# A change to a kernel

A Trainium2 kernel in raw Bass. Each change is traced through the code before it is run; then its result is given, and at the end why.

## The inputs

From the reference program:

~~~python
kernel_name = 'mk_conv_seq_d2_conv_nhwc128_r2_6e53fd'
~~~

The reference program's inputs, by name, type and shape:

~~~text
x: float32 [1, 256, 256, 64]
L0_conv_mask: float32 [1, 256, 256]
L0_conv_ln_w: float32 [64]
L0_conv_ln_b: float32 [64]
L0_conv_W_ap: float32 [64, 64]
L0_conv_b_ap: float32 [64]
L0_conv_W_ag: float32 [64, 64]
L0_conv_b_ag: float32 [64]
L0_conv_W_bp: float32 [64, 64]
L0_conv_b_bp: float32 [64]
L0_conv_W_bg: float32 [64, 64]
L0_conv_b_bg: float32 [64]
L0_conv_W_z: float32 [64, 64]
L0_conv_b_z: float32 [64]
L1_conv_ln1_w: float32 [64]
L1_conv_ln1_b: float32 [64]
L1_conv_left1: float32 [64, 64]
L1_conv_left2: float32 [64, 64]
L1_conv_right1: float32 [64, 64]
L1_conv_right2: float32 [64, 64]
L1_conv_ln2_w: float32 [64]
L1_conv_ln2_b: float32 [64]
L1_conv_out_w: float32 [64, 64]
L1_conv_gate: float32 [64, 64]
~~~

## The kernel

This version passes the check below. Parts that the changes do not touch are left out, as marked.

~~~python
from contextlib import ExitStack
import concourse.bass as bass
from concourse import mybir
F32 = mybir.dt.float32
BF16 = mybir.dt.bfloat16
ALU = mybir.AluOpType
ACT = mybir.ActivationFunctionType
P = 128
C = 64
N = 256
HALVES = N // P
EPS = 1e-5
ROOT_C = C ** 0.5
# ... lines 14 to 16 left out
COLS = 8
STEPS = P // COLS
GRP = 16
GROUPS = P // GRP
CHUNKS = HALVES * GROUPS
CG = 8
GROUPS_C = C // CG
RING = 4
CHUNK_RING = 4
# ... lines 26 to 36 left out
def chunk_of(k):
# ... lines 38 to 41 left out
    elif k < 6 * CHUNKS:
# ... lines 43 to 51 left out
for _k in range(DIRECT, K_END):
    if _k < 4 * CHUNKS:
        LOAD_OF[_k] = _k
    elif _k < 6 * CHUNKS:
# ... lines 56 to 70 left out
P_LAGS = dict(stats=0, root=0, centre=0, norm=1, turn=1, turn_out=2, mix=2, spread=-1,
              gate=1, gate_out=3, scale=3, load=3, residual=4, store=5, gate_load=-3, project=0, gates=1, make=1)
LATE_Z_LAGS = dict(Z_LAGS, turn_x=4, xt=5, col=5, store=6)
LAGS = {
# ... lines 75 to 84 left out
    "p alone": dict(P_LAGS, centre=1, norm=2, turn=2, turn_out=3, mix=3, spread=0, gate=2, gate_out=3, scale=4,
                    load=3, residual=4, store=5),
}
def schedule():
# ... lines 89 to 113 left out
             [128 + 2 * n, 129 + 2 * n], spill=(1, 0, (n - 20) // 3) if n in (20, 23, 26, 29) else None)
    contraction(4, {}, {2 * n: (1, 1, n) for n in range(4)})
    for n in range(STEPS):
        tick("p with chunks", P_BASE + n, [192 + 2 * n, 193 + 2 * n])
    contraction(5)
    for n in range(STEPS):
        tick("p with chunks", P_BASE + STEPS + n, [224 + 2 * n, 225 + 2 * n])
    contraction(6)
    for n in range(STEPS):
        tick("p in contraction", P_BASE + 2 * STEPS + n, unit=(7, n))
    tick("end")
    for n in range(STEPS):
        tick("p alone", P_BASE + 3 * STEPS + n)
    for _ in range(9):
# ... lines 128 to 134 stand in the diff
    steps, halves, of_half = {}, {}, {}
    for t, (phase, m, hs, _, _) in enumerate(TICKS):
        for stage, lag in LAGS.get(phase, {}).items():
            if stage in ("project", "gates", "make"):
                for h in hs:
                    halves.setdefault((stage, t + lag), []).append(h)
                    of_half[(stage, h)] = t + lag
            elif m is not None:
                steps.setdefault((stage, t + lag), []).append(m)
                of_half[(stage, "step", m)] = t + lag
    return steps, halves, of_half
DUE_STEPS, DUE_HALVES, TICK_OF = due_stages()
for _q in range(3):
    _ahead = next(t for t, tick in enumerate(TICKS) if tick[3] == (_q, UNITS - 4))
# ... lines 149 to 186 left out
    groups, before = 0, {}
# ... lines 188 to 211 left out
def triangle_layers(nc, x, mask, ln_w, ln_b, W_ap, b_ap, W_ag, b_ag, W_bp, b_bp, W_bg, b_bg,
# ... lines 213 to 217 left out
    x1_dram = nc.dram_tensor("x1", [N, N, C], F32).ap()
    spill_dram = [nc.dram_tensor(f"spill{n}", [P, HALVES, C, P], F32).ap() for n in range(2)]
    with ExitStack() as ctx:
        def sb(name, shape, dt=F32):
            return ctx.enter_context(nc.sbuf_tensor(name, shape, dt))
        def sem(name):
            return ctx.enter_context(nc.semaphore(name))
# ... lines 225 to 240 left out
        sig = sb("sig", [P, 2, C, COLS])
# ... lines 242 to 256 left out
        ident = sb("ident", [P, P])
# ... lines 258 to 265 left out
        bz_rows = sb("bz_rows", [P, C], BF16)
        ln2 = sb("ln2", [P, 2])
        c_eps = sb("c_eps", [P, COLS])
        minus_half = sb("minus_half", [P, COLS])
        banks = [ctx.enter_context(nc.psum_tensor(f"bank{n}", [P, 2, 512], F32)) for n in range(2)]
        ps_t = ctx.enter_context(nc.psum_tensor("ps_t", [P, COLS // 2, P], F32))
        ps_w = ctx.enter_context(nc.psum_tensor("ps_w", [P, COLS, C], F32))
        newton_p = ps_w[:, 0:2, :].rearrange("p a c -> p (a c)")[:, 0:8 * COLS].rearrange(
            "p (n s t) -> p n s t", n=4, s=2)
        newton_b = banks[0][:, 0, 0:8 * COLS].rearrange("p (n s t) -> p n s t", n=4, s=2)
        ps_x = ctx.enter_context(nc.psum_tensor("ps_x", [P, 2, COLS, P], BF16))
        ps_g = [ps_x[:, n].bitcast(F32).rearrange("p t c -> p (t c)").rearrange(
            "p (t c) -> p t c", c=C) for n in range(2)]
        first_loaded, loaded = sem("first_loaded"), sem("loaded")
# ... lines 280 to 285 stand in the diff
        chunk_landed = [sem(f"chunk_landed{n}") for n in range(CHUNK_RING)]
        gchunk_landed = [sem(f"gchunk_landed{n}") for n in range(2)]
        gate_spread = sem("gate_spread")
        xt_stored = [sem(f"xt_stored{n}") for n in range(2)]
        col_done = sem("col_done")
        col_stored = [sem(f"col_stored{n}") for n in range(4)]
        spilled = [[sem(f"spilled{n}{kh}") for kh in range(HALVES)] for n in range(2)]
        restored = [sem(f"restored{n}") for n in range(GROUPS_C)]
        stats_done, var_done, rooted = sem("stats_done"), sem("var_done"), sem("rooted")
        newton, rooted_z = sem("newton"), sem("rooted_z")
        centred_v, centred_p = sem("centred_v"), sem("centred_p")
        normed, high_done = sem("normed"), sem("high_done")
        low_v, low_p = sem("low_v"), sem("low_p")
        x_turned, xt_done = sem("x_turned"), sem("xt_done")
        projected, gated, made = sem("projected"), sem("gated"), sem("made")
        masked_p, masked_v = sem("masked_p"), sem("masked_v")
        contracted, quad_done = sem("contracted"), sem("quad_done")
        turned, turned_out = sem("turned"), sem("turned_out")
        mixed, added = sem("mixed"), sem("added")
        gate_mm, gate_sig, scaled, summed = (sem("gate_mm"), sem("gate_sig"), sem("scaled"),
                                             sem("summed"))
        def low_by(m):
            if m < 0:
                return low_v, START
            return low_p if low_on_pool(m) else low_v, START + LOWERED[m]
        def centred_by(m):
            if m < 0:
                return centred_v, START
            return centred_p if centre_on_pool(m) else centred_v, START + CENTRED[m]
# ... lines 315 to 321 stand in the diff
            return xc[:, m % 2]
        def root_of(m):
            if by_newton(m):
                return newton_of(newton_pair(m))[:, 2 + m // 2 % 2, m % 2]
            return rstd[:, m % 2]
        scratch = quad[:, :, :].rearrange("p j c -> p (j c)")
        at = [0]
        def temp(rows, width):
            at[0] += width
            assert at[0] <= P * C
            return scratch[0:rows, at[0] - width:at[0]]
        resident = {q: memory.bitcast(BF16).rearrange("p (g j r) -> p g j r", g=GROUPS, j=P)
                    for q, memory in ((0, operand["lhs"][:, 1].rearrange("p c j -> p (c j)")), (2, scratch))}
        cols_staged = [opair[:, :, :].rearrange("p n k -> p (n k)").bitcast(BF16)]
        cols_staged += [staged[:, n] for n in range(STAGED - 1)]
        OWN_STAGED = Z_LATE
        def sig_both(s):
            return sig[:, s].rearrange("p c t -> p (c t)").rearrange("p (o c t) -> p o c t", o=2, c=C)
# ... lines 340 to 343 left out
        sets = [
# ... lines 345 to 348 left out
        raw = [temp(C, C if s[2] is None else 2 * C) for s in sets]
        scaled_w = [temp(C, C if s[2] is None else 2 * C) for s in sets]
        bias_row = [temp(1, 2 * C) if s[3] is not None else None for s in sets]
        norm_w = [temp(C, 1) for _ in range(2)]
        norm_b = [temp(C, 1) for _ in range(2)]
        fold = temp(C, P)
        put_bias = [temp(C, P) for _ in range(2)]
        bz = temp(P, C)
        bz_rest = [temp(P, C) for _ in range(2)]
        bz_part = [temp(P, C // 2).bitcast(BF16) for _ in range(3)]
        prep_ps = [ps_t[:, 0], banks[0][:, 1, 0:2 * C], ps_t[:, 1], ps_t[:, 2], ps_t[:, 3]]
# ... lines 360 to 371 left out
        def set_loads(n):
            dst, wg, wv, bg, bv, layer = sets[n]
            todo = [(raw[n][:, 0:C], wg)]
            if wv is not None:
                todo.append((raw[n][:, C:2 * C], wv))
            if bg is not None:
                todo += [(bias_row[n][:, 0:C], row(bg)), (bias_row[n][:, C:2 * C], row(bv))]
            return todo
        def norm_loads(n):
            w, b = ((ln_w, ln_b), (ln1_w, ln1_b))[n]
            return [(norm_w[n], column(w)), (norm_b[n], column(b))]
        FIRST_SET, OTHER_SETS = 1, (0, 2, 3, 4)
        first_loads = set_loads(FIRST_SET) + norm_loads(0)
        loads = [(mask_kj[:, :, :], mask[0].rearrange("(h p) j -> p h j", p=P))]
        loads += set_loads(0) + norm_loads(1)
        act_loads = set_loads(2) + set_loads(3) + set_loads(4)
        for n, v in enumerate((ln2_w, ln2_b)):
            act_loads += [(ln2[h * C:(h + 1) * C, n:n + 1], column(v)) for h in range(2)]
        act_loads.append((bz, row(b_z).broadcast_to([P, C])))
# ... lines 391 to 398 stand in the diff
            return columns.rearrange("p (j g r) -> p j g r", g=GROUPS, r=GRP)
        block = ctx.enter_context(nc.Block())
        @block.sync
        def _(sp):
            for s in x_stored:
                sp.sem_inc(s, 16)
            def load_x(m):
                kind, rh, ch, c0 = step(m)
                sp.wait_ge(*centred_by(m - RING))
                if m - RING >= X_BASE:
                    sp.wait_ge(x_stored[m % RING], 16 * ((m - RING - X_BASE) // RING + 2))
                if m == P_BASE:
                    for n in range(RING):
                        sp.wait_ge(x_stored[n], 16 * (4 * STEPS // RING + 1))
                src = x1_dram if kind == "p" else x3
                sp.dma_start(xin[:, m % RING], src[rh * P:(rh + 1) * P, ch * P + c0:ch * P + c0 + COLS, :]
                             ).then_inc(x_landed[m % RING], 16)
            def load_chunk(n):
                layer, _, kind, half, group, other = chunk_of(FIRST_OF[n])
                dst, landed = chunk[:, n % CHUNK_RING], chunk_landed[n % CHUNK_RING]
                if n < DIRECT + 2:
                    sp.wait_ge(projected, after(2 * CHUNKS - 1))
                    for b in range(4):
                        sp.wait_ge(col_stored[b], 16 * (Z_LATE - 2 * STEPS) // 4)
                elif n >= DIRECT + CHUNK_RING:
                    sp.wait_ge(projected, after(2 * LAST_OF[ring_before(n)] + 1))
                q = source_of(n)
                if kind == "row":
                    for b in range(2):
                        sp.wait_ge(xt_stored[b], 16 * (rows_through(STEPS * (q + 1) - 1) // 4))
                    sp.dma_start(dst.rearrange("p (g j r) -> p g j r", g=1, r=GRP),
                                 xt_dram[layer][half, :, group:group + 1, other * P:(other + 1) * P, :]
                                 ).then_inc(landed, 16)
                else:
                    for b in range(4):
                        sp.wait_ge(col_stored[b], 16 * STEPS // 4 * (q - 1))
                    sp.dma_start(dst.rearrange("p (j r) -> p j r", r=P),
                                 xcol_dram[other, :, GRP * group:GRP * (group + 1), :]
                                 ).then_inc(landed, 16)
            def load_gate(m):
                _, rh, ch, c0 = step(m)
                w = (m - P_BASE) // 2
                if w == 0:
                    for b in range(2):
                        sp.wait_ge(xt_stored[b], 16 * (rows_through(P_BASE - 1) // 4))
                if w == CHUNKS:
                    sp.wait_ge(projected, after(2 * K_END - 1))
                sp.wait_ge(gate_spread, after(w - 1 if w < CHUNKS else w - 2))
                sp.dma_start(gchunk_of(w).rearrange("p (g j r) -> p g j r", g=GROUPS, r=GRP),
                             xt_dram[1][rh, :, :, ch * P + c0:ch * P + c0 + GRP, :]
                             ).then_inc(gchunk_landed[w % 2], 16)
            def store_x(m):
                _, rh, ch, c0 = step(m)
                sp.wait_ge(added, after(m - X_BASE))
                sp.dma_start(x1_dram[rh * P:(rh + 1) * P, ch * P + c0:ch * P + c0 + COLS, :],
                             xin[:, m % RING]).then_inc(x_stored[m % RING], 16)
            def store_xt(m):
                kind, rh, ch, c0 = step(m)
                pair = m // 2
                sp.wait_ge(xt_done, after(m))
                sp.dma_start(xt_dram[kind == "x"][rh, :, :, ch * P + c0 - COLS:ch * P + c0 + COLS, :],
                             xt[:, pair % 2]).then_inc(xt_stored[pair % 2], 16)
            def store_cols(m):
                _, rh, _, c0 = step(m)
                sp.wait_ge(col_done, after(m))
                sp.dma_start(xcol_dram[rh, :, c0:c0 + COLS, :],
                             col_buffer(m).rearrange("p (j r) -> p j r", r=P)
                             ).then_inc(col_stored[m % 4], 16)
            def store_out(m):
                _, rh, ch, c0 = step(m)
                sp.wait_ge(summed, after(m - P_BASE))
                sp.dma_start(out3[rh * P:(rh + 1) * P, ch * P + c0:ch * P + c0 + COLS, :],
                             xin[:, m % RING]).then_inc(x_stored[m % RING], 16)
            def spill(layer, kh, part):
                if layer == 0:
                    if kh == 0:
                        sp.wait_ge(masked_p, 2 * C // 4 + C // 16 * (part + 1))
                    else:
                        sp.wait_ge(masked_v, UNITS // 4 * (part + 1))
                else:
                    sp.wait_ge(made, after(2 * (NEEDS[4] - (0 if kh else CHUNKS)) - 1))
                cs = slice(C // 4 * part, C // 4 * (part + 1))
                sp.dma_start(spill_dram[layer][:, kh, cs, :],
                             operand["lhs" if layer == 0 else "rhs"][:, kh, cs, :]
                             ).then_inc(spilled[layer][kh], 16)
            def restore(layer, group):
                q = 2 if layer == 0 else 6
                if group == 0:
                    for kh in range(HALVES):
                        sp.wait_ge(spilled[layer][kh], 16 * 4)
                sp.wait_ge(contracted, after(GROUPS_C * q + group))
                cs = slice(CG * group, CG * (group + 1))
                sp.dma_start(operand["lhs" if layer == 0 else "rhs"][:, :, cs, :],
# ... lines 492 to 505 stand in the diff
                    for dst, src in loads_diag:
                        sp.dma_start(dst, src).then_inc(loaded, 16)
                for m in due("keep", t):
                    store_x(m)
                for m in due("store", t, "zx"):
                    if m % 2 and by_rows(m):
                        store_xt(m)
                    if 2 * STEPS <= m < X_BASE:
                        store_cols(m)
                for m in due("store", t, "p"):
                    store_out(m)
                for n in LOADS_AT.get(t, []):
                    load_chunk(n)
# ... lines 519 to 526 left out
            for n in range(RING):
                sp.wait_ge(x_stored[n], 16 * (1 + 8 * STEPS // RING))
        @block.gpsimd
        def _(pool):
# ... lines 531 to 533 left out
            g.memset(ident[:, :], 0.0).then_inc(idents, 1)
# ... lines 535 to 538 left out
            g.memset(c_eps[:, :], C * EPS).then_inc(idents, 1)
            g.memset(ones_b[:, :], 1.0)
            pool.wait_ge(idents, 2)
            g.affine_select(out=ident[:, :], in_=ident[:, :], compare_op=ALU.not_equal, fill=1.0,
                            base=0, pattern=[[-1, P]], channel_multiplier=1).then_inc(idents, 1)
            chain = [0]
            def link(ins):
                chain[0] += 1
                ins.then_inc(prep_p, 1)
                pool.wait_ge(prep_p, chain[0])
            g.memset(fold, 0.0)
            for put in put_bias:
                g.memset(put, 0.0)
            link(g.memset(bz_rows[:, :], 0.0))
            pool.wait_ge(idents, 3)
            for h in range(2):
                last = g.tensor_scalar(fold[:, h * C + 1:(h + 1) * C], ident[0:C, 1:C], ROOT_C, None, ALU.mult)
            link(last)
# ... lines 557 to 577 stand in the diff
                g.tensor_tensor(part, part, table[:, kh, 0:P].unsqueeze(1).broadcast_to([P, 4, P]),
                                ALU.mult).then_inc(masked_p, 1)
            def root(m):
                if m - 2 >= X_BASE:
                    pool.wait_ge(normed, after(m - 2))
                pool.wait_ge(stats_done, after(m))
                g.tensor_tensor(var[:, m % 2], stats[:, m % 4, :, 2], c_eps[:, :], ALU.add).then_inc(var_done, 1)
                pool.wait_ge(var_done, after(m - X_BASE))
                g.tensor_tensor(rstd[:, m % 2], var[:, m % 2], minus_half[:, :], ALU.pow
                                ).then_inc(rooted, 1)
            def centre(m):
                kind, _, _, c0 = step(m)
                h = m % 2
                pool.wait_ge(stats_done, after(m))
# ... lines 592 to 595 left out
                if m >= LAST_BASE:
                    g.tensor_tensor(xc[:, h].rearrange("p t (g c) -> p t g c", c=CG), quadrant(7)[:, c0:c0 + COLS],
                                    stats[:, m % 4, :, 1:2].unsqueeze(3).broadcast_to([P, COLS, GROUPS_C, CG]),
                                    ALU.subtract).then_inc(centred_p, 1)
                    return
                src, lo = (quadrant(4)[:, c0:c0 + COLS], 0) if kind == "p" else (xin[:, m % RING], 1)
                g.tensor_tensor(xc[:, h, :, lo:], src[:, :, lo:],
                                stats[:, m % 4, :, 1:2].broadcast_to([P, COLS, C - lo]),
                                ALU.subtract).then_inc(centred_p, 1)
            def low(m):
                h = m % 2
                pool.wait_ge(high_done, after(m))
                g.tensor_tensor(split[:, h, :, 1, 1:], xc[:, h, :, 1:], split[:, h, :, 0, 1:],
                                ALU.subtract).then_inc(low_p, 1)
            def add_residual(m):
                pool.wait_ge(scaled, after(m - P_BASE))
                pool.wait_ge(x_landed[m % RING], 16 * (m // RING + 1))
                g.tensor_tensor(xin[:, m % RING], xin[:, m % RING], gt[:, m % 2], ALU.add
                                ).then_inc(summed, 1)
            for t in range(T_END):
                for m in due("low", t):
                    if low_on_pool(m):
                        low(m)
                for n in pool_masks_at(t):
                    mask_operand(n)
                for m in due("centre", t):
                    if centre_on_pool(m):
# ... lines 623 to 630 stand in the diff
        @block.scalar
        def _(act):
            a = nc.scalar
# ... lines 634 to 642 stand in the diff
                a.activation(put_bias[0][:, 0:1], norm_b[0], ACT.Copy)
                a.activation(scaled_w[FIRST_SET], raw[FIRST_SET], ACT.Copy, scale=norm_w[0]).then_inc(prep_a, 1)
# ... lines 645 to 668 stand in the diff
                act.wait_ge(made, after(h - 2))
                if together(h):
                    v = banks[s][:, :, :].rearrange("p b (t o c) -> p o c (b t)", o=2, c=2 * C)
                    a.activation(sig_both(s), v[:, :, 0:C, :], ACT.Sigmoid).then_inc(gated, 1)
                    return
                v = banks[s][:, :, :].rearrange("p b (t c) -> p c (b t)", c=2 * C)
                a.activation(sig[:, s], v[:, 0:C, :], ACT.Sigmoid).then_inc(gated, 1)
            def high(m):
                h = m % 2
                act.wait_ge(normed, after(m))
                act.wait_ge(x_turned, after(m - 2))
                a.activation(split[:, h, :, 0, 1:], normed_of(m)[:, :, 1:], ACT.Copy
                             ).then_inc(high_done, 1)
            def turn_out(m):
                o = m - X_BASE
                act.wait_ge(turned, after(o))
                act.wait_ge(mixed, after(o - pairs_of_buffers(m)))
                if o == 0:
                    act.wait_ge(col_stored[OWN_STAGED % 4], 16 * STEPS // 2)
                if m == PAIRED:
                    act.wait_ge(masked_v, 3 * UNITS)
                if m < P_BASE:
                    a.activation(opair_of(m), ps_t[:, :, :], ACT.Copy).then_inc(turned_out, 1)
                else:
                    a.activation(opair_of(m), ps_t[:, :, :], ACT.Identity, scale=ln2[:, 0:1],
                                 bias=ln2[:, 1:2]).then_inc(turned_out, 1)
            def xt_out(m):
                h, pair, q, c0 = m % 2, m // 2, m // STEPS, step(m)[3]
# ... lines 697 to 703 stand in the diff
                    dst = xt[:, pair % 2, :, COLS * h:COLS * (h + 1), :]
                    if n >= 2:
                        act.wait_ge(xt_stored[pair % 2], 16 * (n // 2))
                a.activation(dst.rearrange("p g j r -> p j g r"),
                             ps_x[:, h].rearrange("p j (g r) -> p j g r", r=GRP), ACT.Copy
                             ).then_inc(xt_done, 1)
            def col_out(m):
                act.wait_ge(x_turned, after(m))
                if m >= OWN_STAGED:
                    if m - STAGED >= OWN_STAGED:
                        act.wait_ge(col_stored[m % 4], 16 * ((m - STAGED - 2 * STEPS) // 4 + 1))
                elif m - 4 >= 2 * STEPS:
                    act.wait_ge(col_stored[m % 4], 16 * ((m - 4 - 2 * STEPS) // 4 + 1))
                else:
                    act.wait_ge(projected, after(m - 4))
                a.activation(col_buffer(m).rearrange("p (j r) -> p j r", r=P), ps_x[:, m % 2], ACT.Copy
                             ).then_inc(col_done, 1)
            def gate_out(m):
# ... lines 722 to 726 left out
                a.activation(gt[:, h], ps_g[h], ACT.Sigmoid).then_inc(gate_sig, 1)
            def spread_gate(m):
# ... lines 729 to 733 left out
                a.activation(by_vector(gspread[w % 2]), by_group(gchunk_of(w)), ACT.Copy).then_inc(gate_spread, 1)
            def fill_quadrant(e):
# ... lines 736 to 742 left out
                src = banks[n % 2][:, :, :].rearrange("p b (c j) -> p (b c) j", j=P)
                if q == 3:
                    dst = quadrant(3)[:, n * CG:(n + 1) * CG]
                    src = src.rearrange("p c (n b) -> p c b n", b=2)
                else:
                    dst = quadrant(7)[:, :, n] if q == 7 else quadrant(q)[:, :, n * CG:(n + 1) * CG]
                    src = src.rearrange("p c j -> p j c")
                a.activation(dst, src, ACT.Copy).then_inc(quad_done, 1)
            for t in range(T_END):
# ... lines 752 to 756 left out
                for m in due("turn_out", t):
                    if m >= LAST_BASE:
                        turn_out(m)
                for m in due("gate_out", t):
                    gate_out(m)
                if unit and unit[1] % 2 and unit[0] not in VECTOR_MASKS:
                    fill_quadrant(GROUPS_C * unit[0] + unit[1] // 2)
                for m in due("col", t):
                    col_out(m)
                for h in due_halves("gates", t):
                    gates(h)
                for m in due("high", t):
                    high(m)
                if t == 0:
# ... lines 771 to 781 stand in the diff
                        turn_out(m)
                for m in due("spread", t):
                    if m % 2 == 0:
                        spread_gate(m)
        @block.vector
        def _(dve):
            v = nc.vector
            for s in (stats_done, rooted_z, centred_v, normed, low_v, made, added, scaled):
                dve.sem_inc(s, START)
            for h in range(2):
                v.memset(split[:, h, :, 0, 0:1], 1.0)
                v.memset(split[:, h, :, 1, 0:1], 0.0)
            dve.wait_ge(idents, 3)
            v.tensor_copy(ident_b[:, :], ident[:, :]).then_inc(basics, 1)
            def keep_first():
# ... lines 797 to 811 stand in the diff
                if first_after_contraction(h):
                    dve.wait_ge(contracted, after(GROUPS_BEFORE[h] - 1))
                if h // 2 == 2 * CHUNKS:
                    dve.wait_ge(spilled[0][0], 16 * 4)
                if h // 2 == 2 * CHUNKS + GROUPS:
                    dve.wait_ge(spilled[0][1], 16 * 4)
                if h // 2 == 6 * CHUNKS:
                    dve.wait_ge(spilled[1][0], 16 * 4)
                if h // 2 == 6 * CHUNKS + GROUPS:
                    dve.wait_ge(spilled[1][1], 16 * 4)
                dve.wait_ge(gated, after(h))
                if h // 2 == 4 * CHUNKS:
                    dve.wait_ge(turned, after(3 * STEPS - 1))
                if together(h):
                    v0 = GRP * group + h % 4 * (COLS // 2)
                    for o, name in enumerate(("lhs", "rhs")):
                        ps = banks[s][:, :, :].rearrange("p b (t o c) -> p o c (b t)", o=2, c=2 * C)
                        last = v.tensor_tensor(operand_of(1, name, other)[:, :, v0:v0 + COLS // 2],
                                               ps[:, o, C:2 * C, :], sig_both(s)[:, o], ALU.mult)
                    last.then_inc(made, 1)
                    return
                dst = operand_of(layer, op, other)[:, :, GRP * group + COLS * s:GRP * group + COLS * (s + 1)]
                ps = banks[s][:, :, :].rearrange("p b (t c) -> p c (b t)", c=2 * C)
                v.tensor_tensor(dst, ps[:, C:2 * C, :], sig[:, s], ALU.mult).then_inc(made, 1)
            def mask_unit(q, u):
# ... lines 837 to 843 stand in the diff
            def statistics(m):
                kind, _, _, c0 = step(m)
                h = m % 2
                dve.wait_ge(*centred_by(m - 4))
                if m - 4 < X_BASE or m - 4 >= LAST_BASE:
                    dve.wait_ge(rooted_z, after(newton_pair(m - 4)))
                elif m - 4 < LAST_BASE:
                    dve.wait_ge(var_done, after(m - 4 - X_BASE))
                if kind == "z":
                    dve.wait_ge(x_landed[m % RING], 16 * (m // RING + 1))
                if kind == "x":
                    dve.wait_ge(added, after(m - X_BASE))
                if kind == "p":
                    dve.wait_ge(quad_done, after(GROUPS_C * (5 + (m - P_BASE) // STEPS) - 1))
                for c in range(0, COLS, 2):
                    if c:
                        root_in_gap()
                    if m >= LAST_BASE:
                        src = quadrant(7)[:, c0 + c:c0 + c + 2].rearrange("p a g c -> p g c a")
                    elif kind == "p":
                        src = quadrant(4)[:, c0 + c:c0 + c + 2].rearrange("p a c -> p c a")
                    else:
                        src = xin[:, m % RING, c:c + 2, :].rearrange("p a c -> p c a")
                    last = v.bn_stats(stats[:, m % 4, c:c + 2, :].rearrange("p a s -> p (a s)"), src)
# ... lines 868 to 920 left out
                                ).then_inc(added, 1)
            def centre(m):
                kind, _, _, c0 = step(m)
                h = m % 2
                if m - 2 >= P_BASE:
                    dve.wait_ge(turned, after(m - X_BASE - 2))
                else:
                    dve.wait_ge(*low_by(m - 2))
                dve.wait_ge(stats_done, after(m))
                src, lo = (quadrant(4)[:, c0:c0 + COLS], 0) if kind == "p" else (xin[:, m % RING], 1)
                v.tensor_tensor(xc[:, h, :, lo:], src[:, :, lo:],
                                stats[:, m % 4, :, 1:2].broadcast_to([P, COLS, C - lo]),
                                ALU.subtract).then_inc(centred_v, 1)
# ... lines 934 to 940 stand in the diff
                                root_of(m).unsqueeze(2).broadcast_to([P, COLS, C - lo]),
                                ALU.mult).then_inc(normed, 1)
            def low(m):
                h = m % 2
                dve.wait_ge(high_done, after(m))
                v.tensor_tensor(split[:, h, :, 1, 1:], normed_of(m)[:, :, 1:], split[:, h, :, 0, 1:],
                                ALU.subtract).then_inc(low_v, 1)
            def scale(m):
                n, h = m - P_BASE, m % 2
                dve.wait_ge(gate_sig, after(n))
                dve.wait_ge(mixed, after(m - X_BASE))
                v.tensor_tensor(gt[:, h], ps_w[:, :, :], gt[:, h], ALU.mult).then_inc(scaled, 1)
            for t in range(T_END):
# ... lines 954 to 978 left out
                for m in due("scale", t):
                    scale(m)
# ... lines 981 to 991 left out
                    while unfinished and unfinished[0][0] == m // 2:
                        root_in_gap()
                    normalise(m)
                    root_in_gap()
                for m in due("centre", t):
                    if not centre_on_pool(m):
                        centre(m)
                for m in due("add", t):
                    add(m)
                for m in due("norm", t, "x"):
                    normalise(m)
                while unfinished and unfinished[0][0] in begun_earlier:
                    root_in_gap()
# ... lines 1005 to 1014 stand in the diff
            for s in (x_turned, projected, contracted, turned, mixed, gate_mm):
                pe.sem_inc(s, START)
            pe.wait_ge(basics, 1)
            def prepare(n):
                w = C if sets[n][2] is None else 2 * C
                dst = prep_ps[n][:, 0:w]
                mm(dst, fold, scaled_w[n], start=True, stop=False)
                last = mm(dst, put_bias[sets[n][5]], raw[n], start=False, stop=sets[n][3] is None)
                if sets[n][3] is not None:
                    last = mm(dst, ident[0:1, :], bias_row[n], start=False, stop=True)
                return last
            def prepare_first():
                pe.wait_ge(prep_p, 3)
# ... lines 1028 to 1041 stand in the diff
                                                   mask_kj[:, ih, kh * P:(kh + 1) * P], ident[:, :])
                last.then_inc(prep_pe, 1)
            def project(h):
                k, s = h // 2, h % 2
                layer, op, kind, half, group, other = chunk_of(k)
# ... lines 1047 to 1053 stand in the diff
                elif k < DIRECT:
                    pe.wait_ge(xt_done, after(STEPS * (2 * other + 1) - 1))
                    buf = resident[2 * other]
                else:
                    n = LOAD_OF[k]
                    pe.wait_ge(chunk_landed[n % CHUNK_RING], 16 * ring_uses(n))
                    buf = chunk[:, n % CHUNK_RING]
                pe.wait_ge(made, after(h - 2))
                if first_after_contraction(h):
                    pe.wait_ge(quad_done, after(GROUPS_BEFORE[h] - 2 + s))
                if together(h):
                    ps = banks[s][:, :, :].rearrange("p b (t c) -> p (b t) c", c=4 * C)
                    for n in range(COLS // 2):
                        vec = h % 4 * (COLS // 2) + n
# ... lines 1068 to 1075 left out
                for n in range(COLS):
# ... lines 1077 to 1079 left out
                    elif kind == "row":
# ... lines 1081 to 1106 left out
            def turn(m):
# ... lines 1108 to 1111 left out
                if m < P_BASE:
                    pe.wait_ge(quad_done, after(GROUPS_C * (o // STEPS + 1) - 1))
                    if o < 3 * STEPS:
                        src = quadrant(0)[:, c0:c0 + COLS].rearrange("p (a b) c -> p a (b c)", b=2)
                    else:
                        src = quadrant(3)[:, :, :, c0 // 2:c0 // 2 + COLS // 2].rearrange("p c b n -> p n (c b)")
                else:
                    pe.wait_ge(normed, after(m))
                    src = xc[:, m % 2].rearrange("p (a b) c -> p a (b c)", b=2)
                for n in range(COLS // 2):
                    last = nc.tensor.transpose(ps_t[:, n, :], src[:, n], ident[:, :])
                last.then_inc(turned, 1)
            def mix(m):
# ... lines 1125 to 1127 left out
                if m < P_BASE:
# ... lines 1129 to 1131 left out
                    mm(ps_w[:, :, :], ones_b[:, :],
                       bz_rows[:, :].unsqueeze(1).broadcast_to([P, COLS, C]), start=True, stop=True)
# ... lines 1134 to 1162 left out
            for t in range(T_END):
                unit = unit_at(t)
                if unit and unit[0] in VECTOR_MASKS:
                    contract(*unit)
                for m in due("turn_x", t):
                    turn_x(m)
                for m in due("gate", t):
                    gate_product(m)
                if unit and unit[0] not in VECTOR_MASKS:
                    contract(*unit)
                for h in due_halves("project", t):
                    project(h)
                for m in due("turn", t, "x"):
                    turn(m)
                for m in due("mix", t):
                    mix(m)
                for m in due("turn", t, "p"):
# ... lines 1180 to 1188 stand in the diff
        'L0_conv_b_bg', 'L0_conv_W_z', 'L0_conv_b_z', 'L1_conv_ln1_w', 'L1_conv_ln1_b',
        'L1_conv_left1', 'L1_conv_left2', 'L1_conv_right1', 'L1_conv_right2', 'L1_conv_ln2_w',
        'L1_conv_ln2_b', 'L1_conv_out_w', 'L1_conv_gate']
_OUTS = [((1, 256, 256, 64), 'float32')]
def kernel(**inputs):
    import numpy as _np
    import concourse.bacc as _bacc
    from concourse import mybir as _mybir
    from concourse.bass_utils import run_bass_kernel_spmd as _run
    nc = _bacc.Bacc("TRN2", target_bir_lowering=False, num_devices=1, dynamic_dma_scratch_size=2048)
    arrays, args = {}, []
    for name in _INS:
        a = _np.ascontiguousarray(inputs[name])
        arrays[f"in_{name}_dram"] = a
# ... lines 1203 to 1210 left out
~~~

## The check

Each version is built for the chip and then run in the instruction-level simulator with its race detector on. The run must end, and the outputs must be finite and agree with the reference within bounds. A version can fail by a data race, a semaphore race, a deadlock, NaN or inf, wrong values, a read of memory that it has not written, or a refusal by the build. The simulator fills memory that was never written with NaN and refuses most reads of bytes that still belong to an earlier tile.

## Change 1, to the kernel above

~~~diff
--- before.py
+++ after.py
@@ -128,7 +128,10 @@
         tick("end")
     return ticks
 Z_HALF, Z_LATE = 52, 56
-OTHERS_AT = 7
+OTHERS_AT = 5
+ACT_LOADS = 3
+OTHERS_GAP = 3
+OTHERS_DONE = OTHERS_AT + 4 * OTHERS_GAP
 TICKS = schedule()
 T_END = len(TICKS)
 def due_stages():
@@ -280,6 +283,7 @@
         zeroed = sem("zeroed")
         idents, basics = sem("idents"), sem("basics")
         prep_p, prep_a, prep_pe = sem("prep_p"), sem("prep_a"), sem("prep_pe")
+        scaled_a, kept_a, masks_turned = sem("scaled_a"), sem("kept_a"), sem("masks_turned")
         ready = sem("ready")
         x_landed = [sem(f"x_landed{n}") for n in range(RING)]
         x_stored = [sem(f"x_stored{n}") for n in range(RING)]
@@ -315,7 +319,7 @@
         def newton_of(pair):
             return newton_p if 2 * pair < X_BASE else newton_b
         normed_p = ps_t[:, :, :].rearrange("p n (a c) -> p (n a) c", c=C)
-        NORMED_P = OTHERS_AT + 7
+        NORMED_P = OTHERS_DONE + 2
         def normed_of(m):
             if NORMED_P <= m < X_BASE and not low_on_pool(m):
                 return normed_p
@@ -391,8 +395,9 @@
         loads_diag = [(w_out[n][h * C:(h + 1) * C, h * C:(h + 1) * C], w)
                       for n, w in enumerate((W_z, out_w)) for h in range(2)]
         loads_diag += [(w_pairs[h:P:2, h * C:(h + 1) * C], W_z) for h in range(2)]
+        sp_loads, act_loads = act_loads[ACT_LOADS:], act_loads[:ACT_LOADS]
         FIRST_LOADED = 16 * len(first_loads)
-        LOADED = 16 * (len(loads) + len(act_loads) + len(loads_diag))
+        LOADED = 16 * (len(loads) + len(act_loads) + len(sp_loads) + len(loads_diag))
         def by_group(columns):
             return columns.rearrange("p (g j r) -> p j g r", g=GROUPS, r=GRP)
         def by_vector(columns):
@@ -492,14 +497,12 @@
                              spill_dram[layer][:, :, cs, :]).then_inc(restored[group], 16)
             for m in range(RING):
                 load_x(m)
-            for dst, src in first_loads:
-                sp.dma_start(dst, src).then_inc(first_loaded, 16)
             for t in range(T_END):
                 for m in due("load", t):
                     if m >= RING:
                         load_x(m)
                 if t == 1:
-                    for dst, src in loads:
+                    for dst, src in loads + sp_loads:
                         sp.dma_start(dst, src).then_inc(loaded, 16)
                 if t == 3:
                     sp.wait_ge(zeroed, 1)
@@ -557,21 +560,23 @@
             for h in range(2):
                 last = g.memset(fold[0:1, h * C + 1:(h + 1) * C], -ROOT_C)
             link(last)
-            def prepare_bias():
-                pool.wait_ge(loaded, LOADED)
-                link(g.tensor_copy(bz_part[0], bz))
-                link(g.tensor_tensor(bz_rest[0], bz, bz_part[0], ALU.subtract))
-                link(g.tensor_copy(bz_part[1], bz_rest[0]))
-                link(g.tensor_tensor(bz_rest[1], bz_rest[0], bz_part[1], ALU.subtract))
-                link(g.tensor_copy(bz_part[2], bz_rest[1]))
-                for n in range(3):
-                    last = g.tensor_copy(bz_rows[32 * n:32 * n + 1, :], bz_part[n][32 * n:32 * n + 1, :])
-                link(last)
+            def prepare_bias(n):
+                if n == 0:
+                    pool.wait_ge(loaded, LOADED)
+                if n % 2 == 0:
+                    link(g.tensor_copy(bz_part[n // 2], bz if n == 0 else bz_rest[n // 2 - 1]))
+                elif n < 5:
+                    link(g.tensor_tensor(bz_rest[n // 2], bz if n == 1 else bz_rest[0], bz_part[n // 2],
+                                         ALU.subtract))
+                else:
+                    for i in range(3):
+                        last = g.tensor_copy(bz_rows[32 * i:32 * i + 1, :], bz_part[i][32 * i:32 * i + 1, :])
+                    link(last)
             def mask_operand(n):
                 kh, c = n // (C // 4) % 2, 4 * (n % (C // 4))
                 op, table = ("rhs", mask_kj) if n < 2 * C // 4 else ("lhs", mask_ki)
                 if n == 0:
-                    pool.wait_ge(prep_a, 5)
+                    pool.wait_ge(masks_turned, 1)
                 if c == 0:
                     pool.wait_ge(made, after(CHUNKS * (n // (C // 4) + 1) - 1))
                 part = operand[op][:, kh, c:c + 4, :]
@@ -623,8 +628,8 @@
                         centre(m)
                 for m in due("residual", t):
                     add_residual(m)
-                if t == OTHERS_AT + 1:
-                    prepare_bias()
+                if OTHERS_AT <= t < OTHERS_AT + 6:
+                    prepare_bias(t - OTHERS_AT)
                 for m in due("root", t):
                     if not by_newton(m):
                         root(m)
@@ -634,9 +639,12 @@
             for s in (high_done, xt_done, col_done, gated, quad_done, turned_out, gate_sig,
                       gate_spread):
                 act.sem_inc(s, START)
+            for dst, src in first_loads:
+                act.dma_start(dst, src).then_inc(first_loaded, 16)
+            act.wait_ge(idents, 3)
+            a.activation(sig[0:1, 0, 0, 0:1], ident[0:1, 0:1], ACT.Sigmoid)
             for dst, src in act_loads:
                 act.dma_start(dst, src).then_inc(loaded, 16)
-            act.wait_ge(idents, 3)
             def prepare_first():
                 act.wait_ge(prep_p, 1)
                 act.wait_ge(first_loaded, FIRST_LOADED)
@@ -645,24 +653,23 @@
             def keep_first():
                 act.wait_ge(prep_pe, 1)
                 a.activation(sets[FIRST_SET][0][:, 0, :], prep_ps[FIRST_SET], ACT.Copy).then_inc(prep_a, 1)
-            def prepare_others():
-                act.wait_ge(loaded, LOADED)
-                a.activation(put_bias[1][:, 0:1], norm_b[1], ACT.Copy)
-                a.activation(ln2[:, 0:1], ln2[:, 0:1], ACT.Copy, scale=ROOT_C)
-                for n in OTHER_SETS:
-                    last = a.activation(scaled_w[n], raw[n], ACT.Copy, scale=norm_w[sets[n][5]])
-                last.then_inc(prep_a, 1)
-            def keep_others():
-                act.wait_ge(prep_pe, 2)
-                for n in OTHER_SETS:
-                    w = C if sets[n][2] is None else 2 * C
-                    last = a.activation(sets[n][0][:, 0, :], prep_ps[n][:, 0:w], ACT.Copy)
-                last.then_inc(prep_a, 1)
+            def prepare_other(i):
+                n = OTHER_SETS[i]
+                if i == 0:
+                    act.wait_ge(loaded, LOADED)
+                    a.activation(put_bias[1][:, 0:1], norm_b[1], ACT.Copy)
+                    a.activation(ln2[:, 0:1], ln2[:, 0:1], ACT.Copy, scale=ROOT_C)
+                a.activation(scaled_w[n], raw[n], ACT.Copy, scale=norm_w[sets[n][5]]).then_inc(scaled_a, 1)
+            def keep_other(i):
+                n = OTHER_SETS[i]
+                act.wait_ge(prep_pe, 2 + i)
+                w = C if sets[n][2] is None else 2 * C
+                a.activation(sets[n][0][:, 0, :], prep_ps[n][:, 0:w], ACT.Copy).then_inc(kept_a, 1)
             def keep_masks():
-                act.wait_ge(prep_pe, 3)
+                act.wait_ge(prep_pe, 2 + len(OTHER_SETS))
                 a.activation(mask_ki[:, 0, :], ps_t[:, 0:2, :].rearrange("p a b -> p (a b)"), ACT.Copy)
                 a.activation(mask_ki[:, 1, :], ps_t[:, 2:4, :].rearrange("p a b -> p (a b)"), ACT.Copy
-                             ).then_inc(prep_a, 1)
+                             ).then_inc(masks_turned, 1)
             def gates(h):
                 s = h % 2
                 act.wait_ge(projected, after(h))
@@ -697,7 +704,7 @@
                 n = (rows_through(m) - 1) // 2
                 act.wait_ge(x_turned, after(m))
                 if m == 2 * STEPS:
-                    act.wait_ge(ready, 2)
+                    act.wait_ge(ready, 1 + len(OTHER_SETS))
                 if q in resident:
                     dst = resident[q][:, :, c0:c0 + COLS, :]
                 else:
@@ -771,11 +778,12 @@
                     prepare_first()
                 if t == 2:
                     keep_first()
-                if t == OTHERS_AT:
-                    prepare_others()
-                if t == OTHERS_AT + 2:
-                    keep_others()
-                if t == OTHERS_AT + 4:
+                for i in range(len(OTHER_SETS)):
+                    if t == OTHERS_AT + OTHERS_GAP * i:
+                        prepare_other(i)
+                    if t == OTHERS_AT + OTHERS_GAP * i + 2:
+                        keep_other(i)
+                if t == OTHERS_DONE + 2:
                     keep_masks()
                 for m in due("turn_out", t):
                     if m < LAST_BASE:
@@ -797,15 +805,14 @@
                 w = sets[FIRST_SET][0]
                 dve.wait_ge(prep_a, 2)
                 v.tensor_tensor(w[:, 1, :], prep_ps[FIRST_SET], w[:, 0, :], ALU.subtract).then_inc(ready, 1)
-            def keep_others():
-                dve.wait_ge(prep_a, 4)
-                for n in OTHER_SETS:
-                    w = C if sets[n][2] is None else 2 * C
-                    if n == OTHER_SETS[-1]:
-                        dve.wait_ge(prep_p, 9)
-                    last = v.tensor_tensor(sets[n][0][:, 1, :], prep_ps[n][:, 0:w], sets[n][0][:, 0, :],
-                                           ALU.subtract)
-                last.then_inc(ready, 1)
+            def keep_other(i):
+                n = OTHER_SETS[i]
+                w = C if sets[n][2] is None else 2 * C
+                dve.wait_ge(kept_a, i + 1)
+                if i == len(OTHER_SETS) - 1:
+                    dve.wait_ge(prep_p, 9)
+                v.tensor_tensor(sets[n][0][:, 1, :], prep_ps[n][:, 0:w], sets[n][0][:, 0, :],
+                                ALU.subtract).then_inc(ready, 1)
             def make(h):
                 layer, op, kind, half, group, other = chunk_of(h // 2)
                 s = h % 2
@@ -837,7 +844,7 @@
                 op, low_kh, high_kh = VECTOR_MASKS[q]
                 table, half = (mask_ki, P * (q == 1)) if op == "lhs" else (mask_kj, P)
                 dve.wait_ge(made, after(2 * NEEDS[q] - 1))
-                dve.wait_ge(prep_a, 5)
+                dve.wait_ge(masks_turned, 1)
                 part = operand[op][:, low_kh:high_kh, CG // 2 * u:CG // 2 * (u + 1), :]
                 v.tensor_tensor(part, part, table[:, low_kh:high_kh, half:half + P].unsqueeze(2).broadcast_to(
                     [P, high_kh - low_kh, CG // 2, P]), ALU.mult).then_inc(masked_v, 1)
@@ -934,7 +941,7 @@
             def normalise(m):
                 h, lo = m % 2, 0 if m >= P_BASE else 1
                 if NORMED_P <= m < NORMED_P + 2:
-                    dve.wait_ge(prep_a, 5)
+                    dve.wait_ge(masks_turned, 1)
                 dve.wait_ge(*centred_by(m))
                 dve.wait_ge(*((rooted_z, after(newton_pair(m))) if by_newton(m) else (rooted, after(m - X_BASE))))
                 v.tensor_tensor(normed_of(m)[:, :, lo:], xc[:, h, :, lo:],
@@ -1005,10 +1012,11 @@
                 for m in due("low", t, "x"):
                     if not low_on_pool(m):
                         low(m)
-                if t == 2:
+                if t == 3:
                     keep_first()
-                if t == OTHERS_AT + 2:
-                    keep_others()
+                for i in range(len(OTHER_SETS)):
+                    if t == OTHERS_AT + OTHERS_GAP * i + 3:
+                        keep_other(i)
         @block.tensor
         def _(pe):
             mm = nc.tensor.matmul
@@ -1028,14 +1036,15 @@
                 pe.wait_ge(prep_a, 1)
                 pe.wait_ge(first_loaded, FIRST_LOADED)
                 prepare(FIRST_SET).then_inc(prep_pe, 1)
-            def prepare_others():
-                pe.wait_ge(prep_a, 3)
-                pe.wait_ge(loaded, LOADED)
-                for n in OTHER_SETS:
-                    last = prepare(n)
-                last.then_inc(prep_pe, 1)
+            def prepare_other(i):
+                pe.wait_ge(scaled_a, i + 1)
+                if i == 0:
+                    pe.wait_ge(loaded, LOADED)
+                else:
+                    pe.wait_ge(ready, 1 + i)
+                prepare(OTHER_SETS[i]).then_inc(prep_pe, 1)
             def turn_masks():
-                pe.wait_ge(ready, 2)
+                pe.wait_ge(ready, 1 + len(OTHER_SETS))
                 for kh in range(HALVES):
                     for ih in range(HALVES):
                         last = nc.tensor.transpose(ps_t[:, 2 * kh + ih, :],
@@ -1047,7 +1056,7 @@
                 if h == 0:
                     pe.wait_ge(ready, 1)
                 if h == 2 * CHUNKS:
-                    pe.wait_ge(ready, 2)
+                    pe.wait_ge(ready, 1 + len(OTHER_SETS))
                 if k < CHUNKS:
                     pe.wait_ge(col_done, after(h))
                     buf = chunk[:, k % 2]
@@ -1180,9 +1189,10 @@
                     turn(m)
                 if t == 1:
                     prepare_first()
-                if t == OTHERS_AT + 1:
-                    prepare_others()
-                if t == OTHERS_AT + 4:
+                for i in range(len(OTHER_SETS)):
+                    if t == OTHERS_AT + OTHERS_GAP * i + 1:
+                        prepare_other(i)
+                if t == OTHERS_DONE + 1:
                     turn_masks()
 _INS = ['x', 'L0_conv_mask', 'L0_conv_ln_w', 'L0_conv_ln_b', 'L0_conv_W_ap', 'L0_conv_b_ap',
         'L0_conv_W_ag', 'L0_conv_b_ag', 'L0_conv_W_bp', 'L0_conv_b_bp', 'L0_conv_W_bg',
~~~

### Trace

1. Hunks in order.
- Constants: `OTHERS_AT` 7 to 5, `ACT_LOADS = 3`, `OTHERS_GAP = 3`, `OTHERS_DONE` = 17.
- New semaphores `scaled_a`, `kept_a`, `masks_turned`.
- `NORMED_P` 14 to 19.
- `act_loads` split, the tail becomes `sp_loads`; `LOADED` sums both parts.
- SP: `first_loads` removed; `sp_loads` issued at t == 1 on `loaded`.
- Pool: `prepare_bias` split over ticks 5 to 10; `mask_operand` waits on `masks_turned`.
- ACT start: `first_loads` on `first_loaded`; `idents` wait moved up; new Sigmoid from `ident[0:1, 0:1]` into `sig[0:1, 0, 0, 0:1]`.
- ACT: per-set `prepare_other`, `keep_other`; `keep_masks` waits on `prep_pe` 6; `xt_out` waits on `ready` 5; new ticks.
- DVE: per-set `keep_other`; `mask_unit` and `normalise` wait on `masks_turned`; `keep_first` at t == 3.
- PE: per-set `prepare_other`; `turn_masks` and `project` wait on `ready` 5; new ticks.

2. Loads. `act_loads` holds 4 (set 2) + 4 (set 3) + set 4 + 4 (`ln2`) + 1 (`bz`) entries if sets 2 and 3 carry values and biases; the `sets` lines are left out. The split keeps the total, so `LOADED` is unchanged. Every wait on `loaded` asks for the full `LOADED`. The Trainium skill, DMA: Bandwidth & Descriptors, warns that partial counts on a semaphore shared by DMAs in flight prove nothing; only the full sum is used here and for `FIRST_LOADED`. ACT issuing `first_loads` and later waiting on them in `prepare_first` forms no cycle. SP's t == 1 loads follow `load_x` waits on early steps only, and `loads_diag` needs `zeroed` at t == 3, before the first wait on `LOADED` at tick 5.

3. `prepare_bias` by hand. n=0: copy `bz` to `bz_part[0]`. n=1: `bz_rest[0] = bz - bz_part[0]`. n=2: `bz_part[1]` from `bz_rest[0]`. n=3: `bz_rest[1] = bz_rest[0] - bz_part[1]`. n=4: `bz_part[2]` from `bz_rest[1]`. n=5: three row copies. Six links after three earlier ones bring `prep_p` to 9 at tick 10. DVE `keep_other(3)` waits on `prep_p, 9` at tick 17, so `ready` 5 still implies `bz_rows` is complete. Each `link` waits on its own increment, which orders the chain.

4. Per-set timetable, i = 0..3, sets 0, 2, 3, 4.
- ACT `prepare_other`: ticks 5, 8, 11, 14; `scaled_a` 1..4.
- PE `prepare_other`: ticks 6, 9, 12, 15; `prep_pe` 2..5.
- ACT `keep_other`: ticks 7, 10, 13, 16; waits `prep_pe` 2..5; `kept_a` 1..4.
- DVE `keep_other`: ticks 8, 11, 14, 17; `ready` 2..5.
- PE `turn_masks` tick 18 waits `ready` 5, `prep_pe` becomes 6; ACT `keep_masks` tick 19 waits 6.
Each wait names a value produced at an earlier tick by one engine, so this chain alone has no cycle and no value that two different increments can meet. `prep_a` now ends at 2; the diff replaces the waits on 3, 4 and 5.

5. Does `ps_t` see two engines at once? `ps_t` is 4 × 128 fp32 = 2 KiB, one bank, and `prep_ps[0]`, `[2]`, `[3]`, `[4]` are its four slices. The Trainium skill, PSUM — Partial Sum Buffer, states that any two engines in one bank and quadrant collide, reads included. PE `prepare_other(i)` for i ≥ 1 waits `pe.wait_ge(ready, 1 + i)`: DVE `keep_other(i-1)` finished, and that one waited `kept_a` i. ACT reads after `prep_pe`, DVE after `kept_a`. The bank passes PE, ACT, DVE, PE in strict turns. A later `start=True` clears bits only; the earlier slice has been read already. `turn_masks` overwrites after `ready` 5.

6. `put_bias[1][:, 0:1]` and `ln2` carry no increment of their own; `scaled_a` 1 rides on the following activation, and ScalarE's queue is strict FIFO according to the PSUM page. The scratch holding `raw` and `scaled_w` is reused as `resident[2]`; `xt_out` at m = 32 waits `ready` 5, which follows all PE reads of it.

7. Does the longer timetable deadlock against the main loop? `normalise(19)` and `(20)` wait `masks_turned`, raised at ACT tick 19. The z lags and `schedule()` are left out. The old offsets were `keep_masks` at 11 with `NORMED_P` 14; the new ones are 19 and 19. A cycle through `normalise(19)` would need ACT, before `keep_masks` in tick 19, to wait, directly or through another engine, on DVE work at or behind `normalise(19)`; `high(19)` waits for `normalise(19)` through `normed`, and step 19 cannot start before tick 19 if one step is issued per tick, which the printed `tick` calls suggest but do not prove. `project(0)` needs `ready` 1, now DVE tick 3, and `col_done` first; the tick of `project(0)` is not printed. `project(32)` and `mask_operand(0)` wait on `made` or step counts of 16 halves and more, and on `ready` 5 at tick 17. No printed line shows a cycle.

8. The new activation. Operands are SBUF fp32 of one element, legal for ScalarE. Its read of `ident[0:1, 0:1]` follows `act.wait_ge(idents, 3)`, reached after the memset, the `c_eps` memset and `affine_select`, so the value is written. Its write goes to `sig[0, 0, 0, 0]` and it carries no `then_inc`.

9. Who touches that element next? `gates(h)` with s = 0 writes `sig[:, s]` on the same engine: `a.activation(sig[:, s], v[:, 0:C, :], ACT.Sigmoid).then_inc(gated, 1)`. This is a write after write on ACT. Is it ordered? The queue is strict FIFO, but what orders the pair here is a semaphore path. It runs through later ACT work: `prepare_first` increments `prep_a` 1 on a later activation, PE `prepare_first` waits on it and raises `prep_pe` 1, ACT `keep_first` raises `prep_a` 2, DVE raises `ready` 1, `project(0)` waits `ready` 1 and raises `projected`, and `gates(0)` waits `act.wait_ge(projected, after(h))`. With ACT increments firing on completion in queue order, the dummy write is complete before `gates(0)` writes. DVE `make` reads `sig` only after `gated`. The loads that follow the dummy on the ACT queue touch `raw`, not `sig`.

10. Could `sig` alias something written early? `sig = sb("sig", [P, 2, C, COLS])` is its own tensor; lines 340 to 343 after `sig_both` are left out, and no printed line uses it as staging.

11. Steps 14 to 18 no longer use `normed_p`; `normed_of` returns `xc[:, m % 2]` for them in `normalise`, `high` and DVE `low` alike. `centre(m)` waits `low_by(m - 2)` before overwriting `xc[:, h]`, and `low` waits `high_done`, so both readers finish first. From step 19 `ps_t` is written by DVE only after `masks_turned`, which follows ACT's second read of the bank.

12. Weighing. No fault certain on every schedule appeared. Counts on `loaded`, `prep_p`, `prep_pe`, `ready`, `scaled_a` and `kept_a` agree. The remaining risks are a cycle in the unprinted schedule around ticks 17 to 19 and the unsignalled write into `sig`. The riskiest new access is that write, closed by `act.wait_ge(projected, after(h))` through the `ready` 1 chain. The forecast is a pass.

Verdict before the run: it passes the check (chance of passing: 77 in 100).

### Result

The version failed with a data race.

~~~text
RaceCondition: Serialization hazard (Pool instruction with Q7 core 2 reading SBUF partitions 32-47 then Pool instruction with Q7 core 0 reading SBUF partitions 32-47): the earlier instruction is Pool instruction #40 and engine Pool is only synchronized with Pool instructions through #39 when the current instruction issues; two Q7 cores both reading, or both writing, the same 16 SBUF partitions at the same time can corrupt data and hang the Pool engine (seen on trn2 hardware). Make the Pool engine wait for the earlier instruction's completion before it issues the current one.
Earlier instruction:
I-1580 :  PL TensorTensor wait:S[low_p]>=8 out=[dt.float32@xc_set+513:[[1024, 128], [64, 8], [1, 63]]] in=[dt.float32@xin_set+513:[[2048, 128], [64, 8], [1, 63]], dt.float32@stats_set+25:[[96, 128], [3, 8], [0, 63]]] op=AluOpType.subtract  update:S[centred_p]++1
Current instruction:
I-1582 :  PL TensorCopy out=[dt.bfloat16@bz_rows_set+2048:[[64, 1], [1, 64]]] in=[dt.bfloat16@quad_set+528328:[[16384, 1], [1, 64]]] 
~~~

## Trying a fix

The earlier instruction, #40 (I-1580), is the subtract of Pool `centre`; the current one, I-1582, is the `i = 1` row copy, as offset 2048 = 32 * 64 shows. Cores count from an operand's start partition, so core 0 serves partitions 32-47 in that copy and core 2 serves them in `centre`. Before change 1 the link of `bz_part[2]` stood directly before the row copies and drained Pool. Calling `prepare_bias(t - OTHERS_AT)` once per tick puts that link at tick 9 and the copies at tick 10, behind tick 10's `centre`; the wait then does not reach #40. A repair has to put a Pool completion wait directly before the row copies. Running part 5 in tick 9, right after part 4, supplies it without a new semaphore. No other printed prologue part starts off partition 0.

~~~diff
--- before.py
+++ after.py
@@ -629,6 +629,8 @@
                 for m in due("residual", t):
                     add_residual(m)
-                if OTHERS_AT <= t < OTHERS_AT + 6:
+                if OTHERS_AT <= t < OTHERS_AT + 5:
                     prepare_bias(t - OTHERS_AT)
+                if t == OTHERS_AT + 4:
+                    prepare_bias(5)
                 for m in due("root", t):
                     if not by_newton(m):
~~~

The link of part 4 waits for its own completion, and no Pool instruction stands between that wait and the row copies. The three copies all run on core 0, and the closing link drains them before the next Pool work. `prep_p` still ends at 9, now at tick 9, before the DVE wait at tick 17. What remains is a fault hidden later, such as a cycle around `NORMED_P` or an unordered access to `sig` or `ps_t`; none shows in the printed lines. Chance of passing: 87 in 100.

The patched version passed the check.

The run confirms that with `prepare_bias(5)` called straight after part 4 the race is gone and nothing else is reported; the patched version was not run on a chip. The patch cures the fault: the wait in part 4's `link` now stands directly before the row copies. It gives up only the separate tick for them, so `prepare_bias` ends at tick 9. The try's "A repair has to put a Pool completion wait directly before the row copies" is too strict: any Pool wait for the completion of that `centre`, placed before the `i = 1` copy, would also remove this race.

## Why change 1 failed

The deciding rule comes from the message: two Q7 cores must not both read, or both write, the same 16 partitions at once, even at different bytes. The Trainium skill, GPSIMD Engine Reference, agrees that consecutive Pool instructions are no barrier between cores. Before the change, the wait inside `link(g.tensor_copy(bz_part[2], bz_rest[1]))` protected the row copies. The message reports corruption and hangs on trn2 (not run here).

The trace in hindsight. Step 3 stopped short: "Each `link` waits on its own increment, which orders the chain." That orders the `bz` data flow, but not a Pool instruction issued between that wait and the next piece. The trace knew that the calls were split over ticks 5 to 10, but never looked at the new neighbours of each piece. The printed tick loop can run `low(m)`, `mask_operand(n)`, `centre(m)` and `add_residual(m)` before `prepare_bias(t - OTHERS_AT)`, and `link` waits only after its own instruction, so nothing guards the start of the n = 5 branch. The step's count of 9 on `prep_p` is right.

Step 7 misnames one wait, without bearing on this fault: `mask_operand(0)` waits on `masks_turned`, raised at ACT tick 19, not on `ready` 5.

Step 12's "No fault certain on every schedule appeared" missed this one. The trace named no second fault. Its two risks, the Sigmoid write into `sig` and the waits around ticks 17 to 19, stand unchanged in the patched version, which passed.

To carry over. When a chain of Pool instructions is spread over loop trips, check what now issues directly before each piece. Where the start partitions of two Pool instructions make different cores both read, or both write, the same 16 partitions, the later one needs a wait for the earlier one's completion, even when the two share no bytes.
